# Graph-attention kernel: edge preparation split into tiles 0–41 and 42–47 and started inside the last node steps; fallback threshold set to the partition count

A Trainium2 kernel in raw Bass, reviewed for correctness before it was run.

## The reference

~~~python
import numpy as np
import jax
import jax.numpy as jnp
def _softmax(x, axis=-1):
    return jax.nn.softmax(x, axis=axis)
def _gelu(x):
    return jax.nn.gelu(x, approximate=True)
def _silu(x):
    return jax.nn.silu(x)
def _sigmoid(x):
    return jax.nn.sigmoid(x)
def _layernorm(x, axis=-1, eps=1e-5):
    m = jnp.mean(x, axis=axis, keepdims=True)
    v = jnp.var(x, axis=axis, keepdims=True)
    return (x - m) / jnp.sqrt(v + eps)
def _scatter_add(tgt, idx, src, axis=0):
    return tgt.at[idx].add(src)
def _segment_sum(src, seg, n):
    return jax.ops.segment_sum(src, seg, n)
kernel_name = 'mk_adj_preln_d1_adj_512_47839d'
def setup_inputs(seed: int = 0):
    np.random.seed(seed)
    _w = jnp.asarray
    def _rec_inputs():
        import jax
        import jax.numpy as jnp
        _gk = jax.random.key(seed)
        x = -0.0005963 + 1.001 * jax.random.normal(jax.random.fold_in(_gk, 1), (6144, 512), jnp.float32)
        _a = jax.random.bernoulli(jax.random.fold_in(_gk, 2), 0.000651042, (6144, 6144))
        _a = jnp.logical_or(_a, jnp.swapaxes(_a, -1, -2))
        _a = jnp.logical_or(_a, jnp.eye(6144, dtype=bool))
        adj = _a.astype(jnp.int32)
        return x, adj
    x, adj = _rec_inputs()
    def _L0_gnn_setup():
        import jax, jax.numpy as jnp
        import numpy as np
        N = 6144
        IN_FEATS = 512
        OUT_FEATS = 64
        NHEADS = 8
        ALPHA = 0.2
        NEG_BIG = -9000000000000000.0
        key = jax.random.key(seed)
        k_x, k_adj, k_w, k_a1, k_a2 = jax.random.split(key, 5)
        x = jax.random.normal(k_x, (N, IN_FEATS), dtype=jnp.float32)
        adj = jax.random.randint(k_adj, (N, N), 0, 2, dtype=jnp.int32)
        gain = 1.414
        bw = gain * np.sqrt(6.0 / (IN_FEATS + OUT_FEATS))
        W = jax.random.uniform(k_w, (NHEADS, IN_FEATS, OUT_FEATS), jnp.float32, -bw, bw)
        ba = gain * np.sqrt(6.0 / (OUT_FEATS + 1))
        a1 = jax.random.uniform(k_a1, (NHEADS, OUT_FEATS), jnp.float32, -ba, ba)
        a2 = jax.random.uniform(k_a2, (NHEADS, OUT_FEATS), jnp.float32, -ba, ba)
        return {'x': x, 'adj': adj, 'W': W, 'a1': a1, 'a2': a2}
    _L0_gnn_all = _L0_gnn_setup()
    _L0_gnn_in = {k: v for k, v in _L0_gnn_all.items() if k in ('W', 'a1', 'a2', )}
    del _L0_gnn_all
    return {
        "x": x,
        "adj": adj,
        "L0_gnn_W": _L0_gnn_in["W"],
        "L0_gnn_a1": _L0_gnn_in["a1"],
        "L0_gnn_a2": _L0_gnn_in["a2"],
    }
def reference(x, adj, L0_gnn_W, L0_gnn_a1, L0_gnn_a2):
    import jax
    import jax.numpy as jnp
    def _L0_gnn_ref(x, adj, W, a1, a2):
        import jax, jax.numpy as jnp
        import numpy as np
        N = 6144
        IN_FEATS = 512
        OUT_FEATS = 64
        NHEADS = 8
        ALPHA = 0.2
        NEG_BIG = -9000000000000000.0
        h = jnp.einsum('ni,hif->hnf', x, W)
        s1 = jnp.einsum('hnf,hf->hn', h, a1)
        s2 = jnp.einsum('hnf,hf->hn', h, a2)
        scores = jax.nn.leaky_relu(s1[:, :, None] + s2[:, None, :], negative_slope=ALPHA)
        scores = jnp.where(adj[None] > 0, scores, NEG_BIG)
        att = jax.nn.softmax(scores, axis=-1)
        out = jnp.einsum('hnm,hmf->hnf', att, h)
        out = jnp.transpose(out, (1, 0, 2)).reshape(N, NHEADS * OUT_FEATS)
        return jax.nn.elu(out)
    h = jnp.maximum(_layernorm(x, axis=-1), 0.0)
    x = x + _L0_gnn_ref(h, adj, L0_gnn_W, L0_gnn_a1, L0_gnn_a2)
    return x
_drawn_inputs = setup_inputs
def setup_inputs(seed=0):
    import zlib
    import numpy as np
    out = dict(_drawn_inputs(seed))
    spreads = {}
    factors = {}
    for name, (base, spread) in spreads.items():
        noise = np.random.default_rng([zlib.crc32(name.encode()), seed]).standard_normal(out[name].shape)
        drawn = base * np.exp(spread * noise) if base else spread * noise
        out[name] = jnp.asarray(drawn.astype(out[name].dtype))
    for name, factor in factors.items():
        out[name] = (out[name] * factor).astype(out[name].dtype)
    return out
~~~

## The kernel before

This version passed the check below.

Parts that the change does not touch are left out, as marked.

~~~python
from contextlib import ExitStack
import concourse.bass as bass
from concourse import mybir
ALU = mybir.AluOpType
ACT = mybir.ActivationFunctionType
AX_X = mybir.AxisListType.X
BF16 = mybir.dt.bfloat16
F16 = mybir.dt.float16
F32 = mybir.dt.float32
I32 = mybir.dt.int32
U32 = mybir.dt.uint32
P = 128
SLOTS = 24
CHUNKS = 10
LAYERS = 3
ALPHA = 0.2
EPS = 1e-5
TINY = 1e-20
BIG = 3e38
EXP_LSB = 23
EXP_MASK = 0x7F800000
def gat_preln_kernel(nc, x, adj, W, a1, a2, out):
    N, D = x.shape
    H, _, F = W.shape
    T = N // P
    KT = D // P
    HF = H * F
    WORDS = 512
    SLICES = N // WORDS
    EDGES = CHUNKS * P
    ROW = HF + H
    XW = SLOTS + H + 1
    GROUP = 3
    BANKS = -(-CHUNKS // GROUP)
    EXPW = P + XW
    HALF = HF // 2
    assert N % (2 * P) == 0 and D % P == 0 and BANKS <= 4 and HF == 512 and SLICES * WORDS == N and GROUP * EXPW <= 512
    table = nc.dram_tensor("node_table", [N, ROW], F32, kind="Internal").ap()
    w_view = W.rearrange("(s h) (k p) f -> p k s h f", p=P, s=2)
    with ExitStack() as ctx:
        def sb(name, shape, dt):
            return ctx.enter_context(nc.sbuf_tensor(name, shape, dt))
        def sem(name):
            return ctx.enter_context(nc.semaphore(name))
        psum = ctx.enter_context(nc.psum_tensor("psum", [P, 8, 512], F32))
# ... lines 46 to 171 left out
            sem("dense_diag"), sem("dense_spread"), sem("dense_arg"), sem("dense_exp_done"), sem("dense_prob"))
        dense_begun = sem("dense_begun")
        dense_turned, dense_copied, dense_summed = sem("dense_turned"), sem("dense_copied"), sem("dense_summed")
        dense_att, dense_elu, dense_out_done = sem("dense_att"), sem("dense_elu"), sem("dense_out_done")
        UNROLL = 6
        assert T % UNROLL == 0
        MULT_DVE = 7
        DVE_PARTS = ((0, 2), (2, 4), (4, MULT_DVE))
        LOG_WORDS = WORDS.bit_length() - 1
        DEGREE_READY, DIAG_READY = 1, 15
        def rows(ap, t):
            return ap[bass.ts(t, P), :]
        def each_tile(eng, step, last_lag):
            for t in range(UNROLL):
                step(t // UNROLL, t % UNROLL, lambda k: 0 <= t - k < T)
            with eng.Fori(1, T // UNROLL - 1) as i:
                for r in range(UNROLL):
                    step(i, r, lambda k: True)
            for t in range(T - UNROLL, T + last_lag):
                step(t // UNROLL, t % UNROLL, lambda k: 0 <= t - k < T)
        def landed(i, r, lag, buffers, each=16):
            return each * (i * (UNROLL // buffers) + (r - lag) // buffers + 1)
        block = ctx.enter_context(nc.Block())
        def must_go_dense(eng):
            eng.wait_ge(verdict_step, 3)
            for b in range(2):
                eng.wait_ge(out_stored[b], 16 * (T // 2))
            return eng.value_load(verdict[0:1, 0:1], min_val=0, max_val=P) < P + 1
        def all_visits(eng, before_tile, visit, between, after_tile):
            with eng.Fori(0, T) as t:
                before_tile(t)
                with eng.Fori(0, T) as c:
                    visit(t * (2 * T) + c, t, 0, c)
                between(t)
                with eng.Fori(0, T) as c:
                    visit(t * (2 * T) + c + T, t, 1, c)
                after_tile(t)
# ... lines 209 to 261 left out
        def _(pool):
            nc.gpsimd.memset(ones_f[:], 1.0).then_inc(pool_const, 1)
            nc.gpsimd.memset(ones2[:], 1.0).then_inc(pool_const, 1)
            nc.gpsimd.memset(eps[:], EPS).then_inc(pool_const, 1)
            nc.gpsimd.memset(minus1[:], -1.0).then_inc(pool_const, 1)
            nc.gpsimd.memset(s2_top[:], -BIG).then_inc(pool_const, 1)
            nc.gpsimd.iota(low_bits[:], [[0, WORDS // 256], [-1, 256]], base=255, channel_multiplier=0,
                           allow_small_or_imprecise_dtypes=True).then_inc(pool_const, 1)
            nc.gpsimd.iota(high_bit[:], [[-256, WORDS // 256], [0, 256]], base=WORDS - 256, channel_multiplier=0,
                           allow_small_or_imprecise_dtypes=True).then_inc(pool_const, 1)
            nc.gpsimd.iota(edge_no[:], [[1, EDGES]], base=0, channel_multiplier=0,
                           allow_small_or_imprecise_dtypes=True).then_inc(pool_const, 1)
            nc.gpsimd.iota(edge_less_slot[:], [[P, CHUNKS], [-1, SLOTS]], base=0, channel_multiplier=1,
                           allow_small_or_imprecise_dtypes=True).then_inc(pool_const, 1)
            pool.wait_ge(pool_const, 9)
            nc.gpsimd.affine_select(out=ident[:], in_=ones_f[:], compare_op=ALU.is_equal, fill=0.0, base=0,
# ... lines 278 to 280 left out
            def store_row(i, r, has):
                t = UNROLL * i + r
                if has(1):
                    pool.wait_ge(h_copied, t)
                    b = (r - 1) % 3
                    pool.dma_start(rows(table, t - 1), row_sb[:, b, :]).then_inc(row_stored[b], 16)
                if not has(-3) and has(0):
                    pool.wait_ge(mask_done, t + 1)
# ... lines 289 to 293 left out
            def gather(i, r, has):
                t = UNROLL * i + r
                pool.wait_ge(index_done, t + 1)
                if has(3):
                    pool.wait_ge(aggregated, t - 2)
                pool.sem_inc(gather_begun, 1)
                for c in range(CHUNKS):
                    nc.gpsimd.indirect_dma_start(
                        gath[r % 3][:, c, :], None, table, bass.IndirectOffsetOnAxis(index[:, r % 2, c:c + 1], 0),
                        bounds_check=N - 1, oob_is_err=False).then_inc(gathered[r % 3], 16)
            each_tile(pool, gather, 0)
        @block.scalar
        def _(act):
            def node_step(i, r, has):
                t = UNROLL * i + r
                if has(0):
                    b = r % 2
                    act.wait_ge(shift_done, t + 1)
                    if has(2):
                        act.wait_ge(hn_turned, t - 1)
                    nc.scalar.activation(hn[:, b, :], x_sb[:, r % 3, :], ACT.Relu, scale=rstd[:, b, :],
                                         bias=shift[:, b, :]).then_inc(hn_done, 1)
                if has(-1):
                    b = (r + 1) % 2
                    act.wait_ge(var_done, t + 2)
                    nc.scalar.activation(std[:, b, :], mean_var[:, b, 1:2], ACT.Sqrt, bias=eps[:]).then_inc(std_done, 1)
                if has(0):
                    act.wait_ge(adj_landed[r % 3], landed(i, r, 0, 3))
                    if has(2):
                        act.wait_ge(words_packed, t - 1)
                    nc.scalar.activation(mask[:, r % 2, :], adj_sb[:, r % 3, :], ACT.Relu,
                                         accum_out=adj_sum[:, bass.ds(t, 1)]).then_inc(mask_done, 1)
                    act.wait_ge(hn_turned, t + 1)
                    if has(2):
                        act.wait_ge(h_done, t - 1)
                    nc.scalar.copy(hn_t[:, r % 2, :], turned_ps[r % 2][:]).then_inc(hn_t_done, 1)
                if has(1):
                    b = (r + 1) % 2
                    act.wait_ge(h_done, t)
                    to = (r - 1) % 3
                    if has(4):
                        act.wait_ge(row_stored[to], landed(i, r, 4, 3))
                        act.wait_ge(s2_maxed, t - 3)
                    nc.scalar.copy(values[:, bass.ds(t - 1, 1), SLOTS + 1:XW], h_ps[b][:, 0:1, HALF:HALF + H])
                    nc.scalar.copy(row_sb[:, to, HF:ROW], h_ps[b][:, 1, HALF:HALF + H])
                    nc.scalar.copy(row_sb[:, to, 0:HF].rearrange("p (s w) -> p s w", s=2),
                                   h_ps[b][:, :, 0:HALF]).then_inc(h_copied, 1)
            act.wait_ge(pool_const, 11)
            act.wait_ge(var_done, 1)
            nc.scalar.activation(std[:, 0, :], mean_var[:, 0, 1:2], ACT.Sqrt, bias=eps[:]).then_inc(std_done, 1)
            each_tile(act, node_step, 1)
            def distances(t, r, used):
                if used:
                    act.wait_ge(pick_done, t - 1)
                nc.scalar.activation(off[:, r % 2, :], edge_no[:], ACT.Abs,
                                     bias=neg_middle[:, bass.ds(t, 1)]).then_inc(off_done, 1)
            def copy_expanded(t, r, used):
                act.wait_ge(expanded, t + 1)
                if used:
                    act.wait_ge(aggregated, t - 2)
                full, left = CHUNKS // GROUP, CHUNKS % GROUP
                wide = lambda ap: ap.rearrange("p g (c w) -> p g c w", w=EXPW)
                last = nc.scalar.copy(row_of[r % 3][:, 0:full * GROUP, :].rearrange("p (g c) w -> p g c w", g=full),
                                      wide(expand_ps[:, 0:full, 0:GROUP * EXPW]))
                if left:
                    last = nc.scalar.copy(row_of[r % 3][:, full * GROUP:CHUNKS, :],
                                          wide(expand_ps[:, full:full + 1, 0:left * EXPW])[:, 0])
                last.then_inc(row_of_done, 1)
            act.wait_ge(middle_ready, 1)
            distances(0, 0, False)
            distances(1, 1, False)
            copy_expanded(0, 0, False)
            distances(2, 2, True)
            distances(3, 3, True)
            def weigh(b, c):
                for head in range(H):
                    piece = gath[b][:, c, head * F:(head + 1) * F]
                    last = nc.scalar.mul(piece, piece, gath[b][:, c, HF + head:HF + head + 1])
                last.then_inc(act_weighted, 1)
            def edge_step(i, r, has):
                t = UNROLL * i + r
                if has(1):
                    b = (r - 1) % 3
                    act.wait_ge(score_done, t)
                    act.wait_ge(gathered[b], landed(i, r, 1, 3, 16 * CHUNKS))
                    nc.scalar.activation(gath[b][:, :, HF:ROW], score[:, (r - 1) % 2], ACT.Exp).then_inc(prob_done, 1)
                    act.wait_ge(prob_done, t)
                    for c in range(MULT_DVE, MULT_DVE + 1):
                        weigh(b, c)
# ... lines 383 to 389 left out
                if has(2):
                    act.wait_ge(att_done, t - 1)
                    if has(4):
                        act.wait_ge(res_done, t - 3)
                    nc.scalar.activation(exp_att[:, r % 2, :], att[:, r % 2, :], ACT.Exp).then_inc(exp_done, 1)
                if has(3):
                    b = (r + 1) % 2
                    act.wait_ge(res_done, t - 2)
                    if has(5):
                        act.wait_ge(out_stored[b], landed(i, r, 5, 2))
                    nc.scalar.activation(out_sb[:, b, :], res[:, b, :], ACT.Identity,
                                         bias=minus1[:]).then_inc(out_done, 1)
            each_tile(act, edge_step, 3)
            def dense_exp(v, t, second, c):
                if second:
                    act.wait_ge(dense_arg, t * T + c + 1)
                    nc.scalar.activation(dense.b, dense.b, ACT.Exp).then_inc(dense_exp_done, 1)
            def dense_elu_exp(t):
                act.wait_ge(dense_att, t + 1)
                nc.scalar.activation(dense.exp_att, dense.neg_att, ACT.Exp).then_inc(dense_elu, 1)
            with act.If(must_go_dense(act)):
                all_visits(act, nothing, dense_exp, nothing, dense_elu_exp)
        @block.vector
        def _(dve):
# ... lines 414 to 454 left out
            def extract(t, words):
# ... lines 456 to 465 left out
                dve.wait_ge(step, 4)
                nc.vector.max(keys[:, 16:24], left2[:]).then_inc(step, 1)
                dve.wait_ge(step, 5)
                exp_bits = lambda ap: ap.bitcast(I32)
# ... lines 470 to 472 left out
                dve.wait_ge(step, 7)
                nc.vector.tensor_tensor(rest[:, 1, :], keys[:], high[:, 0, :], ALU.subtract).then_inc(step, 1)
                nc.vector.tensor_scalar(col_i[:], keys_i[:], WORDS - 1, None, ALU.bitwise_and).then_inc(step, 1)
                dve.wait_ge(step, 9)
                nc.vector.tensor_scalar(exp_bits(high[:, 1, :]), exp_bits(rest[:, 1, :]), EXP_MASK, None,
                                        ALU.bitwise_and).then_inc(step, 1)
                nc.vector.tensor_scalar(col_f[:], col_i[:], float(1 - WORDS * (127 + LOG_WORDS)), None,
                                        ALU.add).then_inc(step, 1)
                dve.wait_ge(step, 11)
                nc.vector.tensor_tensor(rest[:, 2, :], rest[:, 1, :], high[:, 1, :],
                                        ALU.subtract).then_inc(step, 1)
                dve.wait_ge(step, 12)
                nc.vector.tensor_scalar(exp_bits(high[:, 2, :]), exp_bits(rest[:, 2, :]), EXP_MASK, None,
# ... lines 486 to 490 left out
                nc.vector.scalar_tensor_tensor(
                    out=cand[:].rearrange("p (l s) -> p l s", l=LAYERS), in0=expo[:].rearrange("p (l s) -> p l s", l=LAYERS),
                    scalar=float(WORDS), in1=col_f[:, None, :].broadcast_to([P, LAYERS, SLOTS]),
                    op0=ALU.mult, op1=ALU.add).then_inc(step, 1)
                dve.wait_ge(step, 15)
                nc.vector.max(list_sb[:, 0:8], cand[:]).then_inc(step, 1)
                dve.wait_ge(step, 16)
                nc.vector.match_replace(cand1[:], list_sb[:, 0:8], cand[:], -BIG).then_inc(step, 1)
                dve.wait_ge(step, 17)
                nc.vector.max(list_sb[:, 8:16], cand1[:]).then_inc(step, 1)
                dve.wait_ge(step, 18)
                nc.vector.match_replace(cand2[:], list_sb[:, 8:16], cand1[:], -BIG).then_inc(step, 1)
                dve.wait_ge(step, 19)
                nc.vector.max(list_sb[:, 16:24], cand2[:]).then_inc(step, 1)
                settle(20)
                nc.vector.tensor_scalar(positive[:], list_sb[:], 0.0, None, ALU.is_gt).then_inc(step, 1)
                nc.vector.tensor_scalar(values[:, bass.ds(t, 1), 0:SLOTS], list_sb[:, None, :], 0.0, None,
                                        ALU.max).then_inc(step, 1)
                settle(2)
                nc.vector.tensor_reduce(degree[:, bass.ds(t, 1)], positive[:], AX_X, ALU.add).then_inc(listed, 1)
            def node_step(i, r, has):
                t = UNROLL * i + r
                if has(-1):
                    scale_shift(t + 1, r + 1, has(1))
                if has(-2):
                    statistics(r + 2, landed(i, r, -2, 3))
                if has(1):
                    b = (r + 1) % 2
                    extract(t - 1, words_ps[b])
                    dve.wait_ge(h_copied, t)
                    if has(2):
                        dve.wait_ge(s2_maxed, t - 1)
                    nc.vector.tensor_tensor(s2_top[:], row_sb[:, (r - 1) % 3, HF:ROW], s2_top[:],
                                            ALU.max).then_inc(s2_maxed, 1)
            statistics(0, 16)
            scale_shift(0, 0, False)
            statistics(1, 16)
            each_tile(dve, node_step, 1)
            prepped = [0]
            def link(instruction):
                prepped[0] += 1
                instruction.then_inc(prep_step, 1)
                dve.wait_ge(prep_step, prepped[0])
            def split(t0, t1):
                link(nc.vector.tensor_copy(part[0][:, t0:t1, :], values[:, t0:t1, :]))
                link(nc.vector.tensor_tensor(part[1][:, t0:t1, 0:SLOTS + 1], values[:, t0:t1, 0:SLOTS + 1],
                                             part[0][:, t0:t1, 0:SLOTS + 1], ALU.subtract))
                link(nc.vector.tensor_tensor(resid[:, t0:t1, :], values[:, t0:t1, SLOTS + 1:XW],
                                             part[0][:, t0:t1, SLOTS + 1:XW], ALU.subtract))
                link(nc.vector.tensor_copy(part[1][:, t0:t1, SLOTS + 1:XW], resid[:, t0:t1, :]))
                nc.vector.tensor_tensor(part2[:, t0:t1, :], resid[:, t0:t1, :], part[1][:, t0:t1, SLOTS + 1:XW],
                                        ALU.subtract).then_inc(prep_ready, 1)
            dve.wait_ge(listed, T)
            link(nc.vector.tensor_copy(degree_b[:], degree[:]))
            degree_ready = prepped[0]
            dve.wait_ge(prep_pe, 1)
            nc.vector.tensor_copy(values[:, :, SLOTS], bank[0][:, 0:T]).then_inc(prep_step, 1)
            prepped[0] += 1
            link(nc.vector.tensor_copy(first_edge[:], bank[0][:, 0:T]))
            nc.vector.tensor_scalar(reach[:], degree[:], 0.5, -0.25, ALU.mult, ALU.add).then_inc(prep_step, 1)
            prepped[0] += 1
            link(nc.vector.scalar_tensor_tensor(out=neg_middle[:], in0=degree[:], scalar=-0.5, in1=first_edge[:],
                                                op0=ALU.mult, op1=ALU.subtract))
            nc.vector.tensor_scalar(neg_middle[:], neg_middle[:], 0.5, None, ALU.add).then_inc(middle_ready, 1)
            dve.wait_ge(h_copied, T)
            split(0, UNROLL)
            def choose(t, r, used):
                dve.wait_ge(off_done, t + 1)
                if used:
                    dve.wait_ge(expanded, t - 1)
                nc.vector.tensor_scalar(pick[r % 2], off[:, r % 2, :], reach[:, bass.ds(t, 1)], None,
                                        ALU.is_le).then_inc(pick_done, 1)
            def select(t, r, indexed):
                mine = row_of[r % 3]
                dve.wait_ge(row_of_done, t + 1)
                nc.vector.tensor_tensor(match[:], edge_less_slot[:],
                                        mine[:, :, P + SLOTS:P + SLOTS + 1].broadcast_to([P, CHUNKS, SLOTS]),
                                        ALU.is_equal).then_inc(step, 1)
                dve.wait_ge(step, 1)
                nc.vector.tensor_tensor(chosen[:], match[:], mine[:, :, P:P + SLOTS], ALU.mult).then_inc(step, 1)
                dve.wait_ge(step, 2)
                nc.vector.tensor_reduce(back[:], chosen[:], AX_X, ALU.add).then_inc(step, 1)
                settle(3)
                if indexed is not None:
                    dve.wait_ge(*indexed)
                nc.vector.tensor_scalar(index[:, r % 2, :], back[:], -1.0, float(N), ALU.mult,
                                        ALU.add).then_inc(index_done, 1)
            def weigh_part(b, c0, c1):
                piece = gath[b][:, c0:c1, 0:HF].rearrange("p c (h f) -> p c h f", h=H)
                nc.vector.tensor_tensor(piece, piece, gath[b][:, c0:c1, HF:ROW, None].broadcast_to([P, c1 - c0, H, F]),
                                        ALU.mult).then_inc(weighted, 1)
            def edge_step(i, r, has):
                t = UNROLL * i + r
                if has(1):
                    b = (r - 1) % 3
                    dve.wait_ge(gathered[b], landed(i, r, 1, 3, 16 * CHUNKS))
                    s1_e = row_of[b][:, :, P + SLOTS + 1:EXPW]
                    nc.vector.tensor_tensor(z[:], s1_e, gath[b][:, :, HF:ROW], ALU.add).then_inc(step, 1)
                    nc.vector.tensor_tensor(zmax[:], s1_e, s2_max[:, None, :].broadcast_to([P, CHUNKS, H]),
                                            ALU.add).then_inc(step, 1)
                    dve.wait_ge(step, 2)
                    nc.vector.scalar_tensor_tensor(out=zl[:], in0=z[:], scalar=ALPHA, in1=z[:], op0=ALU.mult,
                                                   op1=ALU.max).then_inc(step, 1)
                    nc.vector.scalar_tensor_tensor(out=zml[:], in0=zmax[:], scalar=ALPHA, in1=zmax[:], op0=ALU.mult,
                                                   op1=ALU.max).then_inc(step, 1)
                    settle(4)
                    if has(3):
                        dve.wait_ge(prob_done, t - 2)
                    nc.vector.tensor_tensor(score[:, (r - 1) % 2], zl[:], zml[:], ALU.subtract).then_inc(score_done, 1)
                if has(1):
                    dve.wait_ge(prob_done, t)
# ... lines 602 to 608 left out
                if has(2):
                    b = r % 2
                    den_ps = sum_ps[b][:, 1, HALF:HALF + H]
                    dve.wait_ge(aggregated, t - 1)
                    nc.vector.tensor_scalar(den_ok[:, bass.ds(t - 2, 1), :], den_ps[:, None, :], TINY, None,
                                            ALU.is_ge).then_inc(step, 1)
                    nc.vector.tensor_scalar(den[:], den_ps, TINY, None, ALU.max).then_inc(step, 1)
                    dve.wait_ge(step, 2)
                    nc.vector.reciprocal(rden[:], den[:]).then_inc(step, 1)
# ... lines 618 to 621 left out
                    nc.vector.tensor_tensor(
                        heads(att[:, b, :].rearrange("p (s w) -> p s w", s=2)), heads(sum_ps[b][:, :, 0:HALF]),
                        rden[:].rearrange("p (s h) -> p s h", s=2)[:, :, :, None].broadcast_to([P, 2, H // 2, F]),
                        ALU.mult).then_inc(att_done, 1)
                if has(3):
                    b = (r + 1) % 2
                    dve.wait_ge(exp_done, t - 2)
                    dve.wait_ge(x2_landed[r % 3], landed(i, r, 3, 3))
                    if has(4):
                        dve.wait_ge(res_done, t - 3)
                    nc.vector.scalar_tensor_tensor(out=res1[:], in0=exp_att[:, b, :], scalar=1.0, in1=x_sb[:, r % 3, :],
                                                   op0=ALU.min, op1=ALU.add).then_inc(step, 1)
                    settle(1)
                    if has(5):
                        dve.wait_ge(out_done, t - 4)
                    nc.vector.scalar_tensor_tensor(out=res[:, b, :], in0=att[:, b, :], scalar=0.0, in1=res1[:],
                                                   op0=ALU.max, op1=ALU.add).then_inc(res_done, 1)
            choose(0, 0, False)
            choose(1, 1, False)
            select(0, 0, None)
            choose(2, 2, True)
            split(UNROLL, T)
            dve.wait_ge(prep_pe, 2)
            link(nc.vector.tensor_reduce(s2_max1[:], bank[4][0:H, 0:P], AX_X, ALU.max))
            link(nc.vector.tensor_scalar(s2_diag[:], ident[0:H, 0:H], s2_max1[:], None, ALU.mult))
            diag_ready = prepped[0]
            dve.wait_ge(prep_pe, 3)
            link(nc.vector.tensor_copy(s2_max[:], bank[5][:, 0:H]))
            link(nc.vector.tensor_tensor(okays[:], degree[:], adj_sum[:], ALU.is_equal))
            link(nc.vector.tensor_reduce(ok[:, 0:1], okays[:], AX_X, ALU.min))
            link(nc.vector.tensor_tensor(okays[:], degree[:], first_edge[:], ALU.add))
            link(nc.vector.tensor_scalar(okays[:], okays[:], float(EDGES), None, ALU.is_le))
            link(nc.vector.tensor_reduce(ok[:, 1:2], okays[:], AX_X, ALU.min))
            assert (degree_ready, diag_ready) == (DEGREE_READY, DIAG_READY), (degree_ready, diag_ready)
            each_tile(dve, edge_step, 3)
            dve.wait_ge(att_done, T)
            nc.vector.tensor_reduce(ok[:, 2:3], den_ok[:].rearrange("p t h -> p (t h)"), AX_X,
                                    ALU.min).then_inc(verdict_step, 1)
            dve.wait_ge(verdict_step, 1)
            nc.vector.tensor_reduce(ok[:, 3:4], ok[:, 0:3], AX_X, ALU.min).then_inc(verdict_step, 1)
            dve.wait_ge(verdict_pe, 1)
            nc.vector.tensor_copy(verdict[0:1, :], expand_ps[0:1, 0, 0:1]).then_inc(verdict_step, 1)
            def over_nodes(ap):
                return ap[:, :, None].broadcast_to([P, H, P])
            def over_heads(ap):
                return ap[:, None, :].broadcast_to([P, H, P])
            def alone(instruction):
# ... lines 669 to 674 left out
            def dense_visit(v, t, second, c):
                dve.wait_ge(dense_landed, (v + 1) * 32)
                nc.vector.tensor_tensor(dense.diag, over_heads(ident[:]), over_nodes(dense.nodes[:, HF:ROW]),
                                        ALU.mult).then_inc(dense_diag, 1)
                alone(nc.vector.tensor_scalar(dense.mask, dense.adj, 0.0, None, ALU.is_gt))
                dve.wait_ge(dense_spread, v + 1)
# ... lines 681 to 683 left out
                if not second:
# ... lines 685 to 687 left out
                    alone(nc.vector.tensor_reduce(dense.part, dense.b, AX_X, ALU.max))
                    nc.vector.tensor_tensor(dense.top, dense.top, dense.part, ALU.max).then_inc(dense_free, 1)
                    return
                alone(nc.vector.tensor_tensor(dense.a, dense.a, over_nodes(dense.s1), ALU.add))
# ... lines 692 to 696 left out
                alone(nc.vector.tensor_tensor(dense.b, dense.b, over_heads(dense.mask), ALU.mult))
                nc.vector.tensor_scalar(dense.b, dense.b, dense.alone, None, ALU.add).then_inc(dense_prob, 1)
                dve.wait_ge(dense_prob, t * T + c + 1)
                alone(nc.vector.tensor_reduce(dense.part, dense.b, AX_X, ALU.add))
# ... lines 701 to 715 left out
            def dense_finish(t):
# ... lines 717 to 726 left out
                nc.vector.scalar_tensor_tensor(out=dense.out, in0=dense.att, scalar=-1.0, in1=dense.x,
                                               op0=ALU.add, op1=ALU.add).then_inc(dense_out_done, 1)
                dve.wait_ge(dense_stored, (t + 1) * 16)
                dve.sem_inc(dense_tile, 1)
# ... lines 731 to 735 left out
        def _(pe):
            def node_step(i, r, has):
                t = UNROLL * i + r
                if has(1):
                    b = (r + 1) % 2
                    pe.wait_ge(hn_t_done, t)
                    if has(3):
                        pe.wait_ge(h_copied, t - 2)
                    for k in range(KT):
                        for half in range(2):
                            last = nc.tensor.matmul(h_ps[b][:, half, 0:HALF + H], hn_t[:, b, k * P:(k + 1) * P],
                                                    w_sb[:, k, half, :], start=(k == 0), stop=(k == KT - 1))
                    last.then_inc(h_done, 1)
                if has(0):
                    b = r % 2
                    pe.wait_ge(hn_done, t + 1)
                    if has(2):
                        pe.wait_ge(hn_t_done, t - 1)
                    for k in range(KT):
                        last = nc.tensor.transpose(turned_ps[b][:, k * P:(k + 1) * P], hn[:, b, k * P:(k + 1) * P], ident[:])
                    last.then_inc(hn_turned, 1)
                    pe.wait_ge(mask_done, t + 1)
                    if has(2):
                        pe.wait_ge(words_read, t - 1)
                    nc.tensor.matmul(words_ps[b][:], ones2[:], column[:], start=True, stop=False)
                    for j in range(SLICES):
                        last = nc.tensor.matmul(words_ps[b][:], weigh[:, j, :], mask[:, b, j * WORDS:(j + 1) * WORDS],
                                                start=False, stop=(j == SLICES - 1))
                    last.then_inc(words_packed, 1)
            pe.wait_ge(pool_const, 11)
            pe.wait_ge(w_landed, 16 * 2 * KT)
            pe.wait_ge(dve_const, SLICES + 3 + 4 * KT)
            each_tile(pe, node_step, 1)
            pe.wait_ge(prep_step, DEGREE_READY)
            nc.tensor.matmul(bank[0][:, 0:T], before[:], degree_b[:], start=True, stop=True).then_inc(prep_pe, 1)
            pe.wait_ge(s2_maxed, T)
            nc.tensor.transpose(bank[4][0:H, 0:P], s2_top[:], ident[:]).then_inc(prep_pe, 1)
            def expand(t, r, used):
                pe.wait_ge(pick_done, t + 1)
                if used:
                    pe.wait_ge(row_of_done, t)
                for c in range(CHUNKS):
                    one_hot = pick[r % 2][:, c * P:(c + 1) * P]
                    to = expand_ps[:, c // GROUP, (c % GROUP) * EXPW:(c % GROUP + 1) * EXPW]
                    nc.tensor.matmul(to[:, 0:P], one_hot, ident_b[:], start=True, stop=True)
                    nc.tensor.matmul(to[:, P:EXPW], one_hot, part[0][:, bass.ds(t, 1), :].rearrange("p a w -> p (a w)"),
# ... lines 782 to 784 left out
                    last = nc.tensor.matmul(to[:, P:EXPW], one_hot,
                                            part[1][:, bass.ds(t, 1), :].rearrange("p a w -> p (a w)"),
                                            start=False, stop=True)
                last.then_inc(expanded, 1)
            def edge_step(i, r, has):
                t = UNROLL * i + r
                if has(1):
                    b, to = (r - 1) % 3, sum_ps[(r + 1) % 2]
                    if has(3):
                        pe.wait_ge(att_done, t - 2)
                    first_of = {c0: n for n, (c0, _) in enumerate(DVE_PARTS)}
                    for c in range(CHUNKS):
                        if c == MULT_DVE and has(-2):
                            expand(t + 2, r + 2, True)
                        if c in first_of:
                            pe.wait_ge(weighted, len(DVE_PARTS) * (t - 1) + first_of[c] + 1)
                        if c >= MULT_DVE:
                            pe.wait_ge(act_weighted, (CHUNKS - MULT_DVE) * (t - 1) + c - MULT_DVE + 1)
                        one_hot = row_of[b][:, c, 0:P]
                        nc.tensor.matmul(to[:, 0, 0:HALF], one_hot, gath[b][:, c, 0:HALF],
                                         start=(c == 0), stop=(c == CHUNKS - 1))
                        last = nc.tensor.matmul(to[:, 1, 0:HALF + H], one_hot, gath[b][:, c, HALF:ROW],
                                                start=(c == 0), stop=(c == CHUNKS - 1))
                    last.then_inc(aggregated, 1)
                elif has(-2):
                    expand(t + 2, r + 2, True)
            pe.wait_ge(prep_ready, 1)
            expand(0, 0, False)
            expand(1, 1, True)
            pe.wait_ge(prep_step, DIAG_READY)
            nc.tensor.matmul(bank[5][:, 0:H], ones_f[0:H, :], s2_diag[:], start=True, stop=True).then_inc(prep_pe, 1)
            pe.wait_ge(prep_ready, 2)
            each_tile(pe, edge_step, 1)
            pe.wait_ge(verdict_step, 2)
            nc.tensor.matmul(expand_ps[0:1, 0, 0:1], ok[:, 3:4], ones_f[:, 0:1], start=True, stop=True).then_inc(verdict_pe, 1)
            def dense_products(v, t, second, c):
                pe.wait_ge(dense_diag, v + 1)
                for half in range(2):
                    last = nc.tensor.matmul(bank[half][:], ones_f[:], dense.diag[:, half * (H // 2):(half + 1) * (H // 2), :]
                                            .rearrange("p h m -> p (h m)"), start=True, stop=True)
                last.then_inc(dense_spread, 1)
                if second:
                    pe.wait_ge(dense_prob, t * T + c + 1)
                    for h in range(H):
                        last = nc.tensor.transpose(bank[2 + h // (H // 2)][:, (h % (H // 2)) * P:(h % (H // 2) + 1) * P],
                                                   dense.b[:, h, :], ident[:])
                    last.then_inc(dense_turned, 1)
                    pe.wait_ge(dense_copied, t * T + c + 1)
                    for h in range(H):
                        last = nc.tensor.matmul(bank[4][:, h * F:(h + 1) * F], dense.diag[:, h, :],
                                                dense.nodes[:, h * F:(h + 1) * F], start=True, stop=True)
                    last.then_inc(dense_summed, 1)
            with pe.If(must_go_dense(pe)):
                all_visits(pe, nothing, dense_products, nothing, nothing)
def kernel(**inputs):
# ... lines 840 to 845 left out
    for name in ("x", "adj", "L0_gnn_W", "L0_gnn_a1", "L0_gnn_a2"):
        a = _np.ascontiguousarray(inputs[name])
        arrays[f"in_{name}"] = a
        args.append(nc.dram_tensor(f"in_{name}", a.shape, _mybir.dt.from_np(a.dtype), kind="ExternalInput").ap())
    out = nc.dram_tensor("out", inputs["x"].shape, _mybir.dt.float32, kind="ExternalOutput").ap()
# ... lines 851 to 854 left out
~~~

## The change

The first edge tiles should start while the node phase is still finishing. Edge offsets are computed first for the first `EARLY = T - UNROLL` tiles, using the free `turned_ps[0]` bank. The first distances, split and choose are issued inside the last node steps, and the last six tiles are placed later through `bank[5]`. The dense fallback now runs only when the count of passing partitions is below `P`, so a good graph keeps the sparse result.

~~~diff
--- before.py
+++ after.py
@@ -177,9 +177,10 @@
         assert T % UNROLL == 0
         MULT_DVE = 7
         DVE_PARTS = ((0, 2), (2, 4), (4, MULT_DVE))
         LOG_WORDS = WORDS.bit_length() - 1
-        DEGREE_READY, DIAG_READY = 1, 15
+        EARLY = T - UNROLL
+        DEGREE_READY, DIAG_READY = (1, 11), 22
         def rows(ap, t):
             return ap[bass.ts(t, P), :]
         def each_tile(eng, step, last_lag):
             for t in range(UNROLL):
@@ -195,9 +196,9 @@
         def must_go_dense(eng):
             eng.wait_ge(verdict_step, 3)
             for b in range(2):
                 eng.wait_ge(out_stored[b], 16 * (T // 2))
-            return eng.value_load(verdict[0:1, 0:1], min_val=0, max_val=P) < P + 1
+            return eng.value_load(verdict[0:1, 0:1], min_val=0, max_val=P) < P
         def all_visits(eng, before_tile, visit, between, after_tile):
             with eng.Fori(0, T) as t:
                 before_tile(t)
                 with eng.Fori(0, T) as c:
@@ -303,10 +304,31 @@
                         bounds_check=N - 1, oob_is_err=False).then_inc(gathered[r % 3], 16)
             each_tile(pool, gather, 0)
         @block.scalar
         def _(act):
+            def distances(t, r, used):
+                if used:
+                    act.wait_ge(pick_done, t - 1)
+                nc.scalar.activation(off[:, r % 2, :], edge_no[:], ACT.Abs,
+                                     bias=neg_middle[:, bass.ds(t, 1)]).then_inc(off_done, 1)
+            def copy_expanded(t, r, used):
+                act.wait_ge(expanded, t + 1)
+                if used:
+                    act.wait_ge(aggregated, t - 2)
+                full, left = CHUNKS // GROUP, CHUNKS % GROUP
+                wide = lambda ap: ap.rearrange("p g (c w) -> p g c w", w=EXPW)
+                last = nc.scalar.copy(row_of[r % 3][:, 0:full * GROUP, :].rearrange("p (g c) w -> p g c w", g=full),
+                                      wide(expand_ps[:, 0:full, 0:GROUP * EXPW]))
+                if left:
+                    last = nc.scalar.copy(row_of[r % 3][:, full * GROUP:CHUNKS, :],
+                                          wide(expand_ps[:, full:full + 1, 0:left * EXPW])[:, 0])
+                last.then_inc(row_of_done, 1)
             def node_step(i, r, has):
                 t = UNROLL * i + r
+                if not has(0):
+                    act.wait_ge(middle_ready, 1)
+                    distances(0, 0, False)
+                    distances(1, 1, False)
                 if has(0):
                     b = r % 2
                     act.wait_ge(shift_done, t + 1)
                     if has(2):
@@ -341,31 +363,12 @@
             act.wait_ge(pool_const, 11)
             act.wait_ge(var_done, 1)
             nc.scalar.activation(std[:, 0, :], mean_var[:, 0, 1:2], ACT.Sqrt, bias=eps[:]).then_inc(std_done, 1)
             each_tile(act, node_step, 1)
-            def distances(t, r, used):
-                if used:
-                    act.wait_ge(pick_done, t - 1)
-                nc.scalar.activation(off[:, r % 2, :], edge_no[:], ACT.Abs,
-                                     bias=neg_middle[:, bass.ds(t, 1)]).then_inc(off_done, 1)
-            def copy_expanded(t, r, used):
-                act.wait_ge(expanded, t + 1)
-                if used:
-                    act.wait_ge(aggregated, t - 2)
-                full, left = CHUNKS // GROUP, CHUNKS % GROUP
-                wide = lambda ap: ap.rearrange("p g (c w) -> p g c w", w=EXPW)
-                last = nc.scalar.copy(row_of[r % 3][:, 0:full * GROUP, :].rearrange("p (g c) w -> p g c w", g=full),
-                                      wide(expand_ps[:, 0:full, 0:GROUP * EXPW]))
-                if left:
-                    last = nc.scalar.copy(row_of[r % 3][:, full * GROUP:CHUNKS, :],
-                                          wide(expand_ps[:, full:full + 1, 0:left * EXPW])[:, 0])
-                last.then_inc(row_of_done, 1)
-            act.wait_ge(middle_ready, 1)
-            distances(0, 0, False)
-            distances(1, 1, False)
             copy_expanded(0, 0, False)
             distances(2, 2, True)
             distances(3, 3, True)
+            act.wait_ge(middle_ready, 2)
             def weigh(b, c):
                 for head in range(H):
                     piece = gath[b][:, c, head * F:(head + 1) * F]
                     last = nc.scalar.mul(piece, piece, gath[b][:, c, HF + head:HF + head + 1])
@@ -507,26 +510,8 @@
                 nc.vector.tensor_scalar(values[:, bass.ds(t, 1), 0:SLOTS], list_sb[:, None, :], 0.0, None,
                                         ALU.max).then_inc(step, 1)
                 settle(2)
                 nc.vector.tensor_reduce(degree[:, bass.ds(t, 1)], positive[:], AX_X, ALU.add).then_inc(listed, 1)
-            def node_step(i, r, has):
-                t = UNROLL * i + r
-                if has(-1):
-                    scale_shift(t + 1, r + 1, has(1))
-                if has(-2):
-                    statistics(r + 2, landed(i, r, -2, 3))
-                if has(1):
-                    b = (r + 1) % 2
-                    extract(t - 1, words_ps[b])
-                    dve.wait_ge(h_copied, t)
-                    if has(2):
-                        dve.wait_ge(s2_maxed, t - 1)
-                    nc.vector.tensor_tensor(s2_top[:], row_sb[:, (r - 1) % 3, HF:ROW], s2_top[:],
-                                            ALU.max).then_inc(s2_maxed, 1)
-            statistics(0, 16)
-            scale_shift(0, 0, False)
-            statistics(1, 16)
-            each_tile(dve, node_step, 1)
             prepped = [0]
             def link(instruction):
                 prepped[0] += 1
                 instruction.then_inc(prep_step, 1)
@@ -539,22 +524,19 @@
                                              part[0][:, t0:t1, SLOTS + 1:XW], ALU.subtract))
                 link(nc.vector.tensor_copy(part[1][:, t0:t1, SLOTS + 1:XW], resid[:, t0:t1, :]))
                 nc.vector.tensor_tensor(part2[:, t0:t1, :], resid[:, t0:t1, :], part[1][:, t0:t1, SLOTS + 1:XW],
                                         ALU.subtract).then_inc(prep_ready, 1)
-            dve.wait_ge(listed, T)
-            link(nc.vector.tensor_copy(degree_b[:], degree[:]))
-            degree_ready = prepped[0]
-            dve.wait_ge(prep_pe, 1)
-            nc.vector.tensor_copy(values[:, :, SLOTS], bank[0][:, 0:T]).then_inc(prep_step, 1)
-            prepped[0] += 1
-            link(nc.vector.tensor_copy(first_edge[:], bank[0][:, 0:T]))
-            nc.vector.tensor_scalar(reach[:], degree[:], 0.5, -0.25, ALU.mult, ALU.add).then_inc(prep_step, 1)
-            prepped[0] += 1
-            link(nc.vector.scalar_tensor_tensor(out=neg_middle[:], in0=degree[:], scalar=-0.5, in1=first_edge[:],
-                                                op0=ALU.mult, op1=ALU.subtract))
-            nc.vector.tensor_scalar(neg_middle[:], neg_middle[:], 0.5, None, ALU.add).then_inc(middle_ready, 1)
-            dve.wait_ge(h_copied, T)
-            split(0, UNROLL)
+            def place(t0, t1, edges_before):
+                nc.vector.tensor_copy(values[:, t0:t1, SLOTS], edges_before).then_inc(prep_step, 1)
+                prepped[0] += 1
+                link(nc.vector.tensor_copy(first_edge[:, t0:t1], edges_before))
+                nc.vector.tensor_scalar(reach[:, t0:t1], degree[:, t0:t1], 0.5, -0.25, ALU.mult,
+                                        ALU.add).then_inc(prep_step, 1)
+                prepped[0] += 1
+                link(nc.vector.scalar_tensor_tensor(out=neg_middle[:, t0:t1], in0=degree[:, t0:t1], scalar=-0.5,
+                                                    in1=first_edge[:, t0:t1], op0=ALU.mult, op1=ALU.subtract))
+                link(nc.vector.tensor_scalar(neg_middle[:, t0:t1], neg_middle[:, t0:t1], 0.5, None, ALU.add))
+                dve.sem_inc(middle_ready, 1)
             def choose(t, r, used):
                 dve.wait_ge(off_done, t + 1)
                 if used:
                     dve.wait_ge(expanded, t - 1)
@@ -574,8 +556,36 @@
                 if indexed is not None:
                     dve.wait_ge(*indexed)
                 nc.vector.tensor_scalar(index[:, r % 2, :], back[:], -1.0, float(N), ALU.mult,
                                         ALU.add).then_inc(index_done, 1)
+            def node_step(i, r, has):
+                t = UNROLL * i + r
+                if not has(-1) and has(0):
+                    dve.wait_ge(listed, EARLY)
+                    link(nc.vector.tensor_copy(degree_b[:, 0:EARLY], degree[:, 0:EARLY]))
+                    assert prepped[0] == DEGREE_READY[0]
+                if not has(0):
+                    dve.wait_ge(prep_pe, 1)
+                    place(0, EARLY, turned_ps[0][:, 0:EARLY])
+                    split(0, UNROLL)
+                    dve.wait_ge(words_packed, T)
+                    choose(0, 0, False)
+                if has(-1):
+                    scale_shift(t + 1, r + 1, has(1))
+                if has(-2):
+                    statistics(r + 2, landed(i, r, -2, 3))
+                if has(1):
+                    b = (r + 1) % 2
+                    extract(t - 1, words_ps[b])
+                    dve.wait_ge(h_copied, t)
+                    if has(2):
+                        dve.wait_ge(s2_maxed, t - 1)
+                    nc.vector.tensor_tensor(s2_top[:], row_sb[:, (r - 1) % 3, HF:ROW], s2_top[:],
+                                            ALU.max).then_inc(s2_maxed, 1)
+            statistics(0, 16)
+            scale_shift(0, 0, False)
+            statistics(1, 16)
+            each_tile(dve, node_step, 1)
             def weigh_part(b, c0, c1):
                 piece = gath[b][:, c0:c1, 0:HF].rearrange("p c (h f) -> p c h f", h=H)
                 nc.vector.tensor_tensor(piece, piece, gath[b][:, c0:c1, HF:ROW, None].broadcast_to([P, c1 - c0, H, F]),
                                         ALU.mult).then_inc(weighted, 1)
@@ -635,25 +645,28 @@
                     if has(5):
                         dve.wait_ge(out_done, t - 4)
                     nc.vector.scalar_tensor_tensor(out=res[:, b, :], in0=att[:, b, :], scalar=0.0, in1=res1[:],
                                                    op0=ALU.max, op1=ALU.add).then_inc(res_done, 1)
-            choose(0, 0, False)
+            select(0, 0, None)
             choose(1, 1, False)
-            select(0, 0, None)
+            dve.wait_ge(listed, T)
+            link(nc.vector.tensor_copy(degree_b[:, EARLY:T], degree[:, EARLY:T]))
+            assert prepped[0] == DEGREE_READY[1]
             choose(2, 2, True)
+            dve.wait_ge(prep_pe, 3)
+            place(EARLY, T, bank[5][:, 0:T - EARLY])
+            dve.wait_ge(h_copied, T)
             split(UNROLL, T)
-            dve.wait_ge(prep_pe, 2)
             link(nc.vector.tensor_reduce(s2_max1[:], bank[4][0:H, 0:P], AX_X, ALU.max))
             link(nc.vector.tensor_scalar(s2_diag[:], ident[0:H, 0:H], s2_max1[:], None, ALU.mult))
-            diag_ready = prepped[0]
-            dve.wait_ge(prep_pe, 3)
-            link(nc.vector.tensor_copy(s2_max[:], bank[5][:, 0:H]))
+            assert prepped[0] == DIAG_READY
+            dve.wait_ge(prep_pe, 4)
+            link(nc.vector.tensor_copy(s2_max[:], bank[6][:, 0:H]))
             link(nc.vector.tensor_tensor(okays[:], degree[:], adj_sum[:], ALU.is_equal))
             link(nc.vector.tensor_reduce(ok[:, 0:1], okays[:], AX_X, ALU.min))
             link(nc.vector.tensor_tensor(okays[:], degree[:], first_edge[:], ALU.add))
             link(nc.vector.tensor_scalar(okays[:], okays[:], float(EDGES), None, ALU.is_le))
             link(nc.vector.tensor_reduce(ok[:, 1:2], okays[:], AX_X, ALU.min))
-            assert (degree_ready, diag_ready) == (DEGREE_READY, DIAG_READY), (degree_ready, diag_ready)
             each_tile(dve, edge_step, 3)
             dve.wait_ge(att_done, T)
             nc.vector.tensor_reduce(ok[:, 2:3], den_ok[:].rearrange("p t h -> p (t h)"), AX_X,
                                     ALU.min).then_inc(verdict_step, 1)
@@ -753,8 +766,12 @@
                         pe.wait_ge(hn_t_done, t - 1)
                     for k in range(KT):
                         last = nc.tensor.transpose(turned_ps[b][:, k * P:(k + 1) * P], hn[:, b, k * P:(k + 1) * P], ident[:])
                     last.then_inc(hn_turned, 1)
+                    if not has(-1):
+                        pe.wait_ge(prep_step, DEGREE_READY[0])
+                        nc.tensor.matmul(turned_ps[0][:, 0:EARLY], before[:], degree_b[:, 0:EARLY],
+                                         start=True, stop=True).then_inc(prep_pe, 1)
                     pe.wait_ge(mask_done, t + 1)
                     if has(2):
                         pe.wait_ge(words_read, t - 1)
                     nc.tensor.matmul(words_ps[b][:], ones2[:], column[:], start=True, stop=False)
@@ -765,12 +782,8 @@
             pe.wait_ge(pool_const, 11)
             pe.wait_ge(w_landed, 16 * 2 * KT)
             pe.wait_ge(dve_const, SLICES + 3 + 4 * KT)
             each_tile(pe, node_step, 1)
-            pe.wait_ge(prep_step, DEGREE_READY)
-            nc.tensor.matmul(bank[0][:, 0:T], before[:], degree_b[:], start=True, stop=True).then_inc(prep_pe, 1)
-            pe.wait_ge(s2_maxed, T)
-            nc.tensor.transpose(bank[4][0:H, 0:P], s2_top[:], ident[:]).then_inc(prep_pe, 1)
             def expand(t, r, used):
                 pe.wait_ge(pick_done, t + 1)
                 if used:
                     pe.wait_ge(row_of_done, t)
@@ -808,12 +821,18 @@
                     last.then_inc(aggregated, 1)
                 elif has(-2):
                     expand(t + 2, r + 2, True)
             pe.wait_ge(prep_ready, 1)
+            pe.wait_ge(words_read, T)
             expand(0, 0, False)
+            pe.wait_ge(s2_maxed, T)
+            nc.tensor.transpose(bank[4][0:H, 0:P], s2_top[:], ident[:]).then_inc(prep_pe, 1)
             expand(1, 1, True)
+            pe.wait_ge(prep_step, DEGREE_READY[1])
+            nc.tensor.matmul(bank[5][:, 0:T - EARLY], before[:], degree_b[:, EARLY:T], start=True,
+                             stop=True).then_inc(prep_pe, 1)
             pe.wait_ge(prep_step, DIAG_READY)
-            nc.tensor.matmul(bank[5][:, 0:H], ones_f[0:H, :], s2_diag[:], start=True, stop=True).then_inc(prep_pe, 1)
+            nc.tensor.matmul(bank[6][:, 0:H], ones_f[0:H, :], s2_diag[:], start=True, stop=True).then_inc(prep_pe, 1)
             pe.wait_ge(prep_ready, 2)
             each_tile(pe, edge_step, 1)
             pe.wait_ge(verdict_step, 2)
             nc.tensor.matmul(expand_ps[0:1, 0, 0:1], ok[:, 3:4], ones_f[:, 0:1], start=True, stop=True).then_inc(verdict_pe, 1)
~~~

## The check

The check is the build for the chip, then a run in the instruction-level simulator with its race detector on. The run must end, and the outputs must be finite and agree with the reference within bounds. The ways it can end:

A. it passes
B. a data race: two accesses to the same memory (SBUF, PSUM or DRAM) that nothing orders, a PSUM bank conflict among them
C. a semaphore race: a wait that different increments can meet, or an increment or clear that is not ordered with a wait and can change what the wait sees
D. deadlock or hang: instructions wait on each other for ever, whether the build finds the cycle, the simulator stops, or the run times out
E. NaN or inf turns up in an output or on the way
F. wrong values: finite, but they differ from the reference by more than the check allows
G. a read of memory that was never written or still holds another tile's data, or an access out of bounds
H. the build refuses the kernel: no space, an operand or instruction that the hardware rules do not allow, or a check of the builder such as low-precision accumulation
I. the chip stops the program with an error

## The review, before the run

Here T = 48, UNROLL = 6 and EARLY = 42. The new branches `not has(-1) and has(0)` and `not has(0)` fire only at t = 47 and t = 48. Inside `Fori`, `has` is always true, so they emit nothing there.

**Deadlock.**
- PE at t = 47 waits `prep_step` 1. DVE supplies it at the top of its own step 47, which needs only PE work through step 46.
- DVE step 48 waits `prep_pe` 1, issued before PE's word matmuls, then `words_packed` 48, which needs `mask_done` 48 and `words_read` 46.
- `choose(0)` needs `off_done` 1. ACT issues it at the top of step 48 after `middle_ready` 1, which `place` has already sent.
- PE's `words_read` 48 comes from `extract(47)`, after `choose(0)`. `select(0)` needs `row_of_done` 1, after `expand(0)`.
- `choose(2)` needs `off_done` 3, which ACT issues before its wait on `middle_ready` 2. No cycle found.

**Counts.**
- `prep_step`: degree copy 1, place 2–6, split 7–10, second degree copy 11, place 12–16, split 17–20, maximum 21, diagonal 22. This matches `(1, 11), 22` and the three PE waits.
- `prep_pe`: turned 1, transpose 2, `bank[5]` 3, `bank[6]` 4. DVE waits 1, 3, 4; its `bank[4]` read is covered by 3.
- `middle_ready` is raised after the linked in-place add, so `neg_middle` has landed.

**PSUM.**
- `turned_ps[0]` last held tile 46. PE waits `hn_t_done` 47 in the same step before overwriting it.
- DVE's two reads of it finish before `prep_ready` 1, which gates `expand(0)`.
- The other turned bank is covered by `hn_t_done` 48, and `words_ps` by the added `pe.wait_ge(words_read, T)`.
- `expand(0)` no longer follows `h_copied` 48, so `h_ps[1]` must lie outside `expand_ps`. The old code left `bank[4]` and `bank[5]` live across `expand`, so `expand_ps` is most likely banks 0–3. Two turned and two word banks fill those, leaving 4–7 for `h_ps`. The hidden allocation has to confirm this.
- Banks 4, 5 and 6 are written after `s2_maxed` 48, which implies `h_copied` 48. The first aggregation waits on `weighted`, after DVE's reads of all three.

**SBUF.**
- `split(0, 6)` reads the s1 columns of `values`; DVE already waited `h_copied` 47. The slot columns are settled inside `extract`.
- ACT's tile 47 write to `values` touches other bytes. `split(UNROLL, T)` follows both `place` calls and `h_copied` T.
- The two `degree_b`, `first_edge`, `reach` and `neg_middle` column ranges are disjoint. `degree[:, 0:42]` is covered by `listed` 42.
- `dve.wait_ge(words_packed, T)` before `choose(0)` suggests `pick` shares memory with `mask`, and that sharing is ordered.

**Least trusted place.** `distances(0)` and `distances(1)` now write `off` before PE's last h matmuls, and nothing orders them after the tile 47 word matmuls. If `off` shared bytes with `mask[:, 1]`, `hn_t` or `w_sb`, that would be a race. Sharing with `mask[:, 0]` would be safe, since DVE saw `words_packed` 47 before raising `middle_ready`. The allocation is hidden, but the explicit wait for `pick` suggests sharing was considered.

**Numerics.** The prefix matmul is independent per column, so splitting columns keeps its values. `values`, `reach` and `neg_middle` use the old formulas.

The old condition `< P + 1` was always true for a value of at most P, so the earlier pass checked the dense output. Now the sparse output counts. Mean degree is about 9 against 24 slots, and about 1150 edges per tile against 1280. A graph that does not fit fails the verdict and still goes dense.

**Build.** All helpers are defined before use, the asserts hold, and each new PSUM output fits one bank.

A 70%, B 13%, C 2%, D 4%, E 1%, F 6%, G 2%, H 2%, I 0%.

Forecast: A

## The result

The version passed the check.

## Which parts matter

Each of these was run through the same check:

- the change without its part at lines 307 to 364 (from `def node_step(i, r, has):`) of the kernel before: passed the check

## Why

Counts below use T = 48, `UNROLL = 6` and `EARLY = 42`. The full version ran to the end with the race detector on and agreed with the reference.

**New work in the node loop.** `not has(-1) and has(0)` is true only at t = 47, and `not has(0)` only at t = 48. Both trips lie in the unrolled tail of `each_tile`. Inside `Fori`, `has` always returns true.

**No cycle on DVE.** At t = 47 the wait `dve.wait_ge(listed, EARLY)` stands above that step's `extract(46)`. Tiles 0–45 have been issued by then, so 42 is reachable. With `EARLY = T - 1`, the wait for 47 would stand above the `extract(46)` that supplies the 47th increment. DVE would then wait on its own later instruction (not run).

**No cycle between engines.**
- PE's wait `pe.wait_ge(prep_step, DEGREE_READY[0])` stands after its tile 47 transposes, so ACT's `hn_turned` 48 does not depend on it.
- DVE's `prep_pe` 1 comes from the matmul right after that wait.
- `choose(0)` stands behind DVE's wait on `words_packed` T, which PE raises in step 47 after its wait on `words_read` 46. It also waits for ACT's first distance, which needs `middle_ready` 1 from `place`, just above in DVE order.
- PE's `words_read` 48 comes from `extract(47)`, below `choose(0)`. `select(0)` stands after the loop, so it can wait for `expand(0)`.

**The borrowed bank.** `turned_ps[0]` last held tile 46. In step 47, `pe.wait_ge(hn_t_done, t)` shows ACT has read it, and the tile 47 transposes go to the other buffer. The new `start=True` matmul sits between the transposes and the words group, so no accumulation is open on PE. DVE's two reads of the bank finish before `prep_ready` 1, which gates `expand(0)`.

**Order that used to be implied.** Before, `expand(0)` followed `listed` T and `h_copied` T. Now `prep_ready` 1 precedes `extract(47)`. The line `pe.wait_ge(words_read, T)` restores the order with the last words read. Without it, `expand(0)` could overwrite words not yet read if the banks overlap (not run). ACT's last read of `h_ps` no longer orders before `expand(0)`. The clean detector run fits disjoint banks, but the allocation is not visible.

**Counts.** `prep_step` runs:
- degree copy 1, place 2–6, split 7–10;
- second degree copy 11, place 12–16, split 17–20, maximum 21, diagonal 22.

The constants are `(1, 11), 22`, and build-time asserts check them. `prep_pe` reaches 4 and DVE waits for 1, 3 and 4.

**Early distances.** The run with lines 307 to 364 left as before also passed. There, `distances(0)` and `distances(1)` follow ACT's last node step and hence its wait on `h_done` 48. The check accepts both positions, so moving them earlier is not needed for the result.

**Not settled.** The old test `< P + 1` holds for every verdict up to P, so the old pass compared the dense output. The new test `< P` leaves the sparse output when all partitions pass. About 9 edges per node against 24 slots, and about 1150 edges per tile against 1280, make that likely. No output shown says which path ran.

## On a chip

The PSUM page of the Trainium skill says that two engines in one bank and quadrant at once raise an error and spoil data, and `expand(0)` may now run beside ACT's last reads of `h_ps`. The simulator's detector was clean, but nothing shown is a chip run with real engine timing.

## The review in hindsight

The forecast was right. What decided it was the `prep_step` count, 1 to 22 against `(1, 11), 22`, together with the walk through steps 47 and 48, which found no cycle among the waits it lists.

The place it trusted least was the early `off` writes against PE's last h matmuls. The full run shows no race the detector could see, and the run with the ACT part left as before passes as well.

For `mask[:, 0]` it leaned on "DVE saw `words_packed` 47", which rests on lines of `extract` that are left out. Visible lines support the same conclusion. DVE waits `prep_pe` 1 before `place`, and PE issues that matmul after tile 46's words matmuls, whose completion order the tensor engine page supports.

It was also right that the old threshold always took the dense path, so the earlier pass was no evidence for the sparse numbers.

## What to carry to other kernels

When work is hoisted into the tail of an earlier loop, list the orderings the old position gave for free and find the line that now supplies each one, as `pe.wait_ge(words_read, T)` does here. Recount every shared semaphore from the first increment, and check that no engine waits above its own instruction that feeds the wait. When a PSUM bank is borrowed, check the last reader and that no accumulation group is open there, since a starting matmul clears the written-bits of the whole bank in its quadrants.
